# A change to a kernel

A Trainium2 kernel in Tile for eight cores. Each change is traced through the code before it is run; then its result is given, and at the end why.

## The reference

~~~python
import numpy as np
import jax
import jax.numpy as jnp
def _softmax(x, axis=-1):
    return jax.nn.softmax(x, axis=axis)
def _gelu(x):
    return jax.nn.gelu(x, approximate=True)
def _silu(x):
    return jax.nn.silu(x)
def _sigmoid(x):
    return jax.nn.sigmoid(x)
def _layernorm(x, axis=-1, eps=1e-05):
    m = jnp.mean(x, axis=axis, keepdims=True)
    v = jnp.var(x, axis=axis, keepdims=True)
    return (x - m) / jnp.sqrt(v + eps)
def _scatter_add(tgt, idx, src, axis=0):
    return tgt.at[idx].add(src)
def _segment_sum(src, seg, n):
    return jax.ops.segment_sum(src, seg, n)
kernel_name = 'mk_adj_resnorm_d4_adj_r2_22e05a'
def setup_float32(seed: int=0):
    np.random.seed(seed)
    _w = jnp.asarray
    def _rec_inputs():
        import jax
        import jax.numpy as jnp
        _gk = jax.random.key(0)
        x = -0.0005207 + 1.001 * jax.random.normal(jax.random.fold_in(_gk, 1), (4096, 128), jnp.float32)
        _w = (1.0 + jnp.arange(4096, dtype=jnp.float32)) ** (-0.5)
        _w = _w / _w.mean()
        _pij = jnp.clip(0.000976562 * _w[:, None] * _w[None, :], 0.0, 1.0)
        _a = jax.random.uniform(jax.random.fold_in(_gk, 2), (4096, 4096)) < _pij
        _a = jnp.logical_or(_a, jnp.eye(4096, dtype=bool))
        _af = _a.astype(jnp.float32)
        _af = _af * jax.random.uniform(jax.random.fold_in(_gk, 3), (4096, 4096), jnp.float32, 0.05, 1)
        adj = _af
        return (x, adj)
    x, adj = _rec_inputs()
    def _L0_gnn_setup():
        import jax, jax.numpy as jnp
        import numpy as np
        key = jax.random.key(0)
        k1, k2, k3, k4 = jax.random.split(key, 4)
        n, in_dim, out_dim = (8192, 128, 128)
        h = jax.random.normal(k1, (n, in_dim), dtype=jnp.float32)
        adj = jax.random.uniform(k2, (n, n), dtype=jnp.float32)
        W_self = jax.random.normal(k3, (in_dim, out_dim), dtype=jnp.float32) * (1.0 / np.sqrt(in_dim))
        W_neigh = jax.random.normal(k4, (in_dim, out_dim), dtype=jnp.float32) * (1.0 / np.sqrt(in_dim))
        return {'h': h, 'adj': adj, 'W_self': W_self, 'W_neigh': W_neigh}
    _L0_gnn_all = _L0_gnn_setup()
    _L0_gnn_in = {k: v for k, v in _L0_gnn_all.items() if k in ('W_self', 'W_neigh')}
    del _L0_gnn_all
    def _L1_gnn_setup():
        import jax, jax.numpy as jnp
        import numpy as np
        N = 8192
        F_IN = 128
        F_OUT = 128
        key = jax.random.key(0)
        k1, k2, k3, k4 = jax.random.split(key, 4)
        features = jax.random.normal(k1, (N, F_IN), dtype=jnp.float32)
        adj = jax.random.uniform(k2, (N, N), dtype=jnp.float32)
        kernel = jax.random.normal(k3, (F_IN, F_OUT), dtype=jnp.float32) * 0.02
        bias = jax.random.normal(k4, (F_OUT,), dtype=jnp.float32) * 0.02
        return {'features': features, 'adj': adj, 'kernel': kernel, 'bias': bias}
    _L1_gnn_all = _L1_gnn_setup()
    _L1_gnn_in = {k: v for k, v in _L1_gnn_all.items() if k in ('kernel', 'bias')}
    del _L1_gnn_all
    def _L2_gnn_setup():
        import jax, jax.numpy as jnp
        import numpy as np
        N = 4096
        D = 128
        key = jax.random.key(0)
        kx, ka, kw1, kw2 = jax.random.split(key, 4)
        x = jax.random.normal(kx, (N, D), dtype=jnp.float32)
        A = jax.random.uniform(ka, (N, N), dtype=jnp.float32)
        s = 0.05
        W1 = jax.random.normal(kw1, (D, D), dtype=jnp.float32) * s
        b1 = jnp.zeros((D,), dtype=jnp.float32)
        W2 = jax.random.normal(kw2, (D, D), dtype=jnp.float32) * s
        b2 = jnp.zeros((D,), dtype=jnp.float32)
        return {'x': x, 'A': A, 'W1': W1, 'b1': b1, 'W2': W2, 'b2': b2}
    _L2_gnn_all = _L2_gnn_setup()
    _L2_gnn_in = {k: v for k, v in _L2_gnn_all.items() if k in ('W1', 'b1', 'W2', 'b2')}
    del _L2_gnn_all
    def _L3_gnn_setup():
        import jax, jax.numpy as jnp
        import numpy as np
        N = 8192
        U = 128
        AVG_DEGREE = 32
        key = jax.random.key(0)
        kx, ka, kw = jax.random.split(key, 3)
        x = jax.random.normal(kx, (N, U), dtype=jnp.float32)
        adj = (jax.random.uniform(ka, (N, N)) < AVG_DEGREE / N).astype(jnp.float32)
        W = jax.random.normal(kw, (U, U), dtype=jnp.float32) * 0.05
        b = jnp.zeros((U,), dtype=jnp.float32)
        return {'x': x, 'adj': adj, 'W': W, 'b': b}
    _L3_gnn_all = _L3_gnn_setup()
    _L3_gnn_in = {k: v for k, v in _L3_gnn_all.items() if k in ('W', 'b')}
    del _L3_gnn_all
    return {'x': x, 'adj': adj, 'L0_gnn_W_self': _L0_gnn_in['W_self'], 'L0_gnn_W_neigh': _L0_gnn_in['W_neigh'], 'L1_gnn_kernel': _L1_gnn_in['kernel'], 'L1_gnn_bias': _L1_gnn_in['bias'], 'L2_gnn_W1': _L2_gnn_in['W1'], 'L2_gnn_b1': _L2_gnn_in['b1'], 'L2_gnn_W2': _L2_gnn_in['W2'], 'L2_gnn_b2': _L2_gnn_in['b2'], 'L3_gnn_W': _L3_gnn_in['W'], 'L3_gnn_b': _L3_gnn_in['b']}
def reference_float32(x, adj, L0_gnn_W_self, L0_gnn_W_neigh, L1_gnn_kernel, L1_gnn_bias, L2_gnn_W1, L2_gnn_b1, L2_gnn_W2, L2_gnn_b2, L3_gnn_W, L3_gnn_b):
    import jax
    import jax.numpy as jnp
    def _L0_gnn_ref(h, adj, W_self, W_neigh):
        import jax, jax.numpy as jnp
        import numpy as np
        deg = jnp.clip(jnp.sum(adj, axis=1, keepdims=True), 1.0)
        h_neigh = adj @ h / deg
        return h @ W_self + h_neigh @ W_neigh
    def _L1_gnn_ref(features, adj, kernel, bias):
        import jax, jax.numpy as jnp
        import numpy as np
        N = 8192
        F_IN = 128
        F_OUT = 128
        xw = features @ kernel
        out = adj @ xw
        return jax.nn.relu(out + bias)
    def _L2_gnn_ref(x, A, W1, b1, W2, b2):
        import jax, jax.numpy as jnp
        import numpy as np
        N = 4096
        D = 128
        h = jax.nn.relu(jnp.matmul(A, jnp.matmul(x, W1)) + b1)
        h = jax.nn.relu(jnp.matmul(A, jnp.matmul(h, W2)) + b2)
        return h
    def _L3_gnn_ref(x, adj, W, b):
        import jax, jax.numpy as jnp
        import numpy as np
        N = 8192
        U = 128
        AVG_DEGREE = 32
        adj = jax.lax.stop_gradient(adj)
        neigh1 = adj @ x
        x1 = jax.nn.swish(neigh1 @ W + b)
        neigh2 = adj @ x1
        x2 = jax.nn.swish(neigh2 @ W + b)
        return x2
    x = _layernorm(x + _L0_gnn_ref(x, adj, L0_gnn_W_self, L0_gnn_W_neigh), axis=-1)
    x = _layernorm(x + _L1_gnn_ref(x, adj, L1_gnn_kernel, L1_gnn_bias), axis=-1)
    x = _layernorm(x + _L2_gnn_ref(x, adj, L2_gnn_W1, L2_gnn_b1, L2_gnn_W2, L2_gnn_b2), axis=-1)
    x = _layernorm(x + _L3_gnn_ref(x, adj, L3_gnn_W, L3_gnn_b), axis=-1)
    return x
_drawn_inputs = setup_float32
def setup_float32(seed=0):
    import zlib
    import numpy as np
    out = dict(_drawn_inputs(seed))
    spreads = {'L2_gnn_b1': (0.0, 0.1), 'L2_gnn_b2': (0.0, 0.1), 'L3_gnn_b': (0.0, 0.1)}
    factors = {}
    for name, (base, spread) in spreads.items():
        noise = np.random.default_rng([zlib.crc32(name.encode()), seed]).standard_normal(out[name].shape)
        drawn = base * np.exp(spread * noise) if base else spread * noise
        out[name] = jnp.asarray(drawn.astype(out[name].dtype))
    for name, factor in factors.items():
        out[name] = (out[name] * factor).astype(out[name].dtype)
    return out
def setup_inputs():
    return {k: jnp.asarray(v).astype(jnp.bfloat16) for k, v in setup_float32(0).items()}
def reference(**inputs):
    out = reference_float32(**{k: v.astype(jnp.float32) for k, v in inputs.items()})
    return jax.tree.map(lambda v: v.astype(jnp.bfloat16), out)
~~~

## The kernel

This version passes the check below.

~~~python
from concourse import mybir
import concourse.bass as bass
from concourse.masks import make_identity
F32 = mybir.dt.float32
BF = mybir.dt.bfloat16
ALU = mybir.AluOpType
ACTF = mybir.ActivationFunctionType
ET = mybir.EngineType
GROUPS = [list(range(8))]
QUARTERS = [(0, 0), (1, 0), (2, 0), (3, 0), (0, 1), (1, 1), (2, 1), (3, 1), (0, 2), (1, 2), (0, 3), (1, 3), (2, 2), (2, 3), (3, 2), (3, 3)]
LOADS = [("A", *e) for e in QUARTERS]
for _before, _load in (((0, 3), ("own",)), ((0, 3), ("W", "L0_gnn_W_self")), ((0, 3), ("W", "L0_gnn_W_neigh")), ((2, 0), ("X", 0)), ((2, 1), ("X", 1)), ((1, 2), ("X", 2)), ((2, 2), ("X", 3))):
    LOADS.insert(LOADS.index(("A", *_before)), _load)
def input_shard_spec():
    return {"adj": (("core_a", "core_b", "hbm"), None)}
def kernel(tc, ins, outs):
    nc = tc.nc
    out = outs[0]
    x, adj = ins["x"], ins["adj"]
    WN = ["L0_gnn_W_neigh", "L1_gnn_kernel", "L2_gnn_W1", "L2_gnn_W2", "L3_gnn_W", "L3_gnn_W"]
    BN = [None, "L1_gnn_bias", "L2_gnn_b1", "L2_gnn_b2", "L3_gnn_b", "L3_gnn_b"]
    with tc.sbuf_pool(name="sb", bufs=1) as pool, tc.psum_pool(name="ps", bufs=1) as pp:
        A = [[pool.tile([128, 1024], BF, name=f"A{t}_{g}") for g in range(4)] for t in range(4)]
        X = pool.tile([128, 8, 2, 256], BF, name="X")
        own = pool.tile([128, 2, 256], BF, name="own")
        W = {n: pool.tile([128, 128], BF, name=n) for n in WN[:5] + ["L0_gnn_W_self"]}
        B = {n: pool.tile([128, 128], BF, name=n) for n in BN[1:5]}
        def load_a(t, g):
            u, v = t // 2, t % 2
            src = adj[u * 256:(u + 1) * 256, g * 1024:(g + 1) * 1024].rearrange("(p v) j -> p v j", v=2)
            nc.sync.dma_start(out=A[t][g][:], in_=src[:, v, :])
        def load_x(g):
            src = x[g * 1024:(g + 1) * 1024, :].rearrange("(r u p v) d -> p r u (v d)", r=2, u=2, p=128)
            nc.sync.dma_start(out=X[:, g * 2:g * 2 + 2, :, :], in_=src)
        def load_w(n):
            nc.sync.dma_start(out=W[n][:], in_=ins[n][:, :])
        def load_b(n):
            nc.sync.dma_start(out=B[n][:], in_=ins[n].rearrange("(o d) -> o d", o=1).broadcast_to([128, 128]))
        with tc.manual_schedule(engines={ET.SP}):
            for e in LOADS:
                if e[0] == "own":
                    rank = nc.sync.partition_id()
                    nc.sync.dma_start(out=own[:], in_=x[bass.ds(rank * 512, 512), :].rearrange("(u p v) d -> p u (v d)", u=2, p=128))
                elif e[0] == "A":
                    load_a(*e[1:])
                elif e[0] == "X":
                    load_x(e[1])
                else:
                    load_w(e[1])
            for q in range(1, 5):
                load_w(WN[q])
                load_b(BN[q])
        idf = pool.tile([128, 128], F32, name="idf")
        warm = pool.tile([128, 512], BF, name="warm")
        idb = pool.tile([128, 128], BF, name="idb")
        eps = pool.tile([128, 1], F32, name="eps")
        expo = pool.tile([128, 1], F32, name="expo")
        dummy = pool.tile([128, 2], F32, name="dummy")
        with tc.manual_schedule(engines={ET.DVE, ET.Activation}):
            nc.vector.memset(warm[:], 0.0)
            nc.vector.memset(eps[:], 1e-5)
            nc.vector.memset(expo[:], -0.5)
            nc.scalar.activation(out=dummy[:, 0:1], in_=eps[:], func=ACTF.Sqrt)
            make_identity(nc, idf[:])
            nc.vector.tensor_copy(idb[:], idf[:])
        AT = pool.tile([128, 16, 512], F32, name="AT")
        ATb = AT[:].bitcast(BF).rearrange("p g (i two) -> p g two i", two=2)
        H = [[pool.tile([128, 8, 128], BF, name=f"H{q}_{t}") for t in range(4)] for q in range(5)]
        HO = [pool.tile([128, 8, 2, 128], BF, name=f"HO{u}") for u in range(2)]
        junk = pool.tile([128, 1024], BF, name="junk")
        junk2 = pool.tile([128, 1024], BF, name="junk2")
        degp = pool.tile([128, 4, 4], F32, name="degp")
        deg = pool.tile([128, 4], F32, name="deg")
        z2 = pool.tile([128, 4, 128], F32, name="z2")
        xT = pool.tile([128, 4, 128], BF, name="xT")
        tp = [pp.tile([128, 512], F32, name=f"tp{i}") for i in range(3)]
        yps = [pp.tile([128, 512], F32, name=f"y{i}") for i in range(4)]
        misc = pp.tile([128, 512], F32, name="misc")
        resid = [None] * 4
        clock = [0]
        events = []
        def at(delay, fn):
            events.append((clock[0] + delay, len(events), fn))
        fired = set()
        def advance(n):
            clock[0] += n
            while True:
                due = sorted(e for e in ((d, i) for d, i, _ in events) if e[0] <= clock[0] and e[1] not in fired)
                if not due:
                    return
                fired.add(due[0][1])
                events[due[0][1]][2]()
        shared = [t[:] for row in H for t in row] + [t[:] for t in HO]
        with tc.collective(replica_groups=GROUPS, shared_outs=shared, sems=8) as cc:
            def send(q, t, src):
                dst, buf = (H[q][t][:], H[q][t]) if q < 5 else (HO[t // 2][:, :, t % 2, :], HO[t // 2])
                sem = cc.sems[q % 2 * 4 + t]
                inc = cc.remote_dma_broadcast_einops(dst, src[:], remote_sem=sem, repeat="R p f -> S p R f")
                cc.wait_inc(sem, inc, acquire=[dst])
            def mm(q, t, r, b, start, stop):
                u, v = t // 2, t % 2
                lhs = X[:, r, u, v * 128:(v + 1) * 128] if q == 0 else H[q - 1][t][:, r, :]
                nc.tensor.matmul(yps[b][:, 0:128], lhs, ATb[:, r * 2 + u, v, b * 128:(b + 1) * 128], start=start, stop=stop)
                advance(1)
            def finish(q, t):
                yt = pool.tile([128, 128], BF, name=f"yt{q}_{t}")
                nc.scalar.copy(yt[:], yps[t][:, 0:128])
                z = yps[t][:, 128:256] if q == 0 else (tp + [misc])[t][:, 0:128]
                o = pool.tile([128, 128], BF, name=f"o{q}_{t}")
                s = pool.tile([128, 128], F32, name=f"s{q}_{t}")
                mv = pool.tile([128, 2], F32, name=f"mv{q}_{t}")
                sd = pool.tile([128, 1], F32, name=f"sd{q}_{t}")
                bias_on_pe = (q, t) in ((1, 0), (5, 2), (5, 3))
                bias_on_dve = q > 0 and not bias_on_pe
                pool_rstd = q == 5 or q == 0 and t < 2
                st = pool.tile([128, 6], F32, name=f"st{q}_{t}")
                zb = pool.tile([128, 128], F32, name=f"zb{q}_{t}")
                zz = zb[:] if bias_on_dve else z
                def project():
                    if bias_on_pe:
                        nc.tensor.matmul(z, idb[:], B[BN[q]][:], start=True, stop=False)
                        clock[0] += 1
                    nc.tensor.matmul(z, yt[:], W[WN[q]][:], start=not bias_on_pe, stop=True)
                    clock[0] += 1
                def bias():
                    nc.vector.tensor_tensor(out=zb[:], in0=z, in1=B[BN[q]][:], op=ALU.add)
                def act():
                    if q == 2:
                        nc.vector.tensor_scalar(out=o[:], in0=zz, scalar1=0.0, scalar2=None, op0=ALU.max)
                    elif q == 4:
                        nc.scalar.activation(out=o[:], in_=zz, func=ACTF.Silu)
                    elif q == 5:
                        nc.scalar.activation(out=zb[:], in_=zz, func=ACTF.Silu)
                def add():
                    if q == 0:
                        nc.vector.scalar_tensor_tensor(out=s[:], in0=zz, scalar=deg[:, t:t + 1], in1=z2[:, t, :], op0=ALU.mult, op1=ALU.add)
                    elif q == 5:
                        nc.vector.tensor_tensor(out=s[:], in0=zb[:], in1=resid[t][:], op=ALU.add)
                    else:
                        nc.vector.scalar_tensor_tensor(out=s[:], in0=zz, scalar=0.0, in1=resid[t][:], op0=ALU.max, op1=ALU.add)
                def stats():
                    nc.vector.bn_stats(st[:], s[:])
                def aggr():
                    nc.vector.bn_aggr(mv[:], st[:])
                def rstd1():
                    if pool_rstd:
                        nc.vector.tensor_scalar(out=mv[:, 1:2], in0=mv[:, 1:2], scalar1=1e-5, scalar2=None, op0=ALU.add)
                        nc.gpsimd.tensor_tensor(out=sd[:], in0=mv[:, 1:2], in1=expo[:], op=ALU.pow)
                    else:
                        nc.scalar.activation(out=sd[:], in_=mv[:, 1:2], func=ACTF.Sqrt, bias=eps[:])
                def rstd2():
                    nc.vector.reciprocal(out=sd[:], in_=sd[:])
                def norm():
                    nc.vector.tensor_scalar(out=o[:], in0=s[:], scalar1=mv[:, 0:1], scalar2=sd[:], op0=ALU.subtract, op1=ALU.mult)
                    resid[t] = o
                    if q == 5 and t == 3:
                        nc.vector.tensor_copy(HO[0][:, 4, 0, 0:1], HO[0][:, 4, 0, 0:1])
                wait = 4 if (q, t) == (0, 2) else 0
                steps = [(8 + wait, project)]
                c = 11 + (8 if (q, t) == (0, 1) else wait)
                if bias_on_dve:
                    steps.append((c, bias))
                    c += 5
                if q in (2, 4, 5):
                    steps.append((c, act))
                    c += 4
                if q not in (2, 4):
                    steps += [(c, add), (c + 5, stats), (c + 10, aggr), (c + 13, rstd1)]
                    c += 18
                    if not pool_rstd:
                        steps.append((c, rstd2))
                        c += 3
                    else:
                        c += 9 if q == 5 else 10
                    steps.append((c, norm))
                    c += 6
                if (q, t) == (0, 2):
                    steps[1:] = [(15, add), (20, stats), (31, aggr), (32, rstd1), (42, rstd2), (45, norm)]
                    c = 50
                if q in (1, 3):
                    k = 5 if bias_on_dve else 0
                    steps[1:] = [(14 + k, add), (19 + k, stats), (24 + k, aggr), (27 + k, rstd1), (32 + k, rstd2), (36 + k, norm)]
                    if bias_on_dve:
                        steps.append((14, bias))
                    c = 41 + k
                steps.append((c, lambda: send(q, t, o)))
                for d, fn in steps:
                    at(d, fn)
            with tc.manual_schedule(engines={ET.PE, ET.Activation, ET.DVE, ET.Pool}):
                for k in range(6):
                    nc.tensor.matmul(misc[:], warm[:, 0:128], warm[:], start=True, stop=True)
                made = [0]
                def transp(t, g):
                    pt = tp[made[0] % 3]
                    made[0] += 1
                    Af = A[t][g][:].bitcast(F32)
                    for i in range(4):
                        nc.tensor.transpose(pt[:, i * 128:(i + 1) * 128], Af[:, i * 128:(i + 1) * 128], idf[:])
                        advance(2)
                    nc.scalar.copy(AT[:, g * 4:(g + 1) * 4, t * 128:(t + 1) * 128], pt[:].rearrange("p (k i) -> p k i", k=4))
                def row_sums(t, g):
                    nc.vector.tensor_scalar(out=junk[:], in0=A[t][g][:], scalar1=1.0, scalar2=None,
                                            op0=ALU.mult, op1=ALU.add, accum_out=degp[:, t, g:g + 1])
                def row_sums_act(t, g):
                    nc.scalar.activation(out=junk2[:], in_=A[t][g][:], func=ACTF.Copy, accum_out=degp[:, t, g:g + 1])
                def degree(t, start, step):
                    d = deg[:, t:t + 1]
                    at(start, lambda: nc.vector.reduce_sum(out=d, in_=degp[:, t, :], axis=mybir.AxisListType.X))
                    at(start + step, lambda: nc.vector.tensor_scalar(out=d, in0=d, scalar1=1.0, scalar2=None, op0=ALU.max))
                    at(start + 2 * step, lambda: nc.vector.reciprocal(out=d, in_=d))
                def mm0(t, g):
                    for i in range(4):
                        ru = g * 4 + i
                        for v in range(2):
                            mm(0, (ru % 2) * 2 + v, ru // 2, t, start=(ru == 0 and v == 0), stop=(ru == 15 and v == 1))
                    if g == 3:
                        finish(0, t)
                xTp = misc[:].bitcast(BF)[:, 0:512]
                def own_t(*_):
                    for k in range(4):
                        u, v = k // 2, k % 2
                        nc.tensor.transpose(xTp[:, k * 128:(k + 1) * 128], own[:, u, v * 128:(v + 1) * 128], idb[:])
                    nc.scalar.copy(xT[:].rearrange("p k i -> p (k i)"), xTp)
                def own_z(*_):
                    for k in range(4):
                        nc.tensor.matmul(misc[:, k * 128:(k + 1) * 128], xT[:, k, :], W["L0_gnn_W_self"][:], start=True, stop=True)
                    nc.vector.tensor_tensor(out=z2[:].rearrange("p k d -> p (k d)"), in0=misc[:], in1=own[:].rearrange("p u f -> p (u f)"), op=ALU.add)
                emit = {"T": transp, "M": mm0, "S": row_sums, "R": row_sums_act, "X": own_t, "Z": own_z}
                degrees = {"D0": (0, 0, 0), "D1": (1, 0, 4), "D2": (2, 1, 4), "D3": (3, 1, 8)}
                plan = ("T0 T1 S0 M0 T2 S1 M1 T3 S2 M2 T4 S3 M3 T5 S4 M4 T6 S5 M5 T7 S6 M6 T8 S7 M7 T9 S8 M8 X S9 T10 M9 S10 D0 Z T11 S11 M10 D1 "
                        "T12 M11 T13 M12 R12 S13 T14 S14 D2 T15 M13 S15 D3 M14 M15")
                for step in plan.split():
                    if step in degrees:
                        degree(*degrees[step])
                        advance(0)
                    else:
                        emit[step[0]](*(QUARTERS[int(step[1:])] if len(step) > 1 else ()))
                for q in range(1, 6):
                    if q == 4:
                        at(44, lambda: nc.scalar.activation(out=dummy[:, 1:2], in_=eps[:], func=ACTF.Silu))
                    order = [(0, 0), (0, 1), (0, 2), (0, 3), (1, 0)]
                    if q == 1:
                        order += [(1, 1), (1, 2), (2, 0), (2, 1, 0, 4), (3, 0), (2, 1, 4, 8), (3, 1), (2, 2), (3, 2)]
                    elif q in (2, 4):
                        order += [(1, 1), (1, 2), (2, 0), (2, 1), (3, 0), (3, 1), (2, 2), (3, 2)]
                    else:
                        order += [(2, 0), (3, 0), (1, 1), (2, 1), (3, 1), (1, 2), (2, 2), (3, 2)]
                    order += [(1, 3), (2, 3), (3, 3)]
                    for k, b, *part in order:
                        for r in range(*(part or (8,))):
                            mm(q, k, r, b, start=(k == 0 and r == 0), stop=(k == 3 and r == 7))
                        if k == 3:
                            finish(q, b)
                while len(fired) < len(events):
                    advance(4)
        dst = out.rearrange("(r u p v) d -> p r u (v d)", r=8, u=2, p=128)
        for u, r0, r1 in ((0, 0, 4), (0, 4, 8), (1, 0, 8)):
            nc.sync.dma_start(out=dst[:, r0:r1, u, :], in_=HO[u][:, r0:r1, :, :].rearrange("p r v d -> p r (v d)"))
~~~

## The check

Each version is built for the chip and then run in the instruction-level simulator with its race detector on. The run must end, and the outputs must be finite and agree with the reference within bounds. A version can fail by a data race, a semaphore race, a deadlock, NaN or inf, wrong values, a read of memory that it has not written, or a refusal by the build. The simulator fills memory that was never written with NaN and refuses most reads of bytes that still belong to an earlier tile. Tile gives a tile its slot at its first write; tiles of one tag take their slots in the order in which the code first writes them, while other ready work may be reordered; a deadlock over slots is found when the kernel is built. The race detector takes semaphore waits and drains, with what follows from them, as order. Queue order serves between TensorE's matmuls and transposes, except in the row-tile case below; on another engine it does not order a compute instruction's write after an earlier compute instruction's read, whatever the distance. It also counts as data races, when nothing orders them, two engines on one PSUM bank and 32-partition quadrant, reads included; two matmuls from different row tiles of one tiling mode into one bank and quadrant; and two Pool instructions in which different Q7 cores both read or both write the same 16 partitions, the cores being counted from each operand's start partition. A wait on an engine's compute instruction covers its earlier compute instructions. Most reads of SBUF or PSUM bytes last written under another tensor's name are refused, padding included.

## Change 1, to the kernel above

~~~diff
--- before.py
+++ after.py
@@ -69,7 +69,7 @@
         HO = [pool.tile([128, 8, 2, 128], BF, name=f"HO{u}") for u in range(2)]
         junk = pool.tile([128, 1024], BF, name="junk")
         junk2 = pool.tile([128, 1024], BF, name="junk2")
-        degp = pool.tile([128, 4, 4], F32, name="degp")
+        degp = pool.tile([128, 4, 5], F32, name="degp")
         deg = pool.tile([128, 4], F32, name="deg")
         z2 = pool.tile([128, 4, 128], F32, name="z2")
         xT = pool.tile([128, 4, 128], BF, name="xT")
@@ -156,7 +156,7 @@
                     if q == 5 and t == 3:
                         nc.vector.tensor_copy(HO[0][:, 4, 0, 0:1], HO[0][:, 4, 0, 0:1])
                 wait = 4 if (q, t) == (0, 2) else 0
-                steps = [(8 + wait, project)]
+                steps = [(7 if (q, t) == (1, 0) else 8 + wait, project)]
                 c = 11 + (8 if (q, t) == (0, 1) else wait)
                 if bias_on_dve:
                     steps.append((c, bias))
@@ -179,7 +179,9 @@
                     c = 50
                 if q in (1, 3):
                     k = 5 if bias_on_dve else 0
-                    steps[1:] = [(14 + k, add), (19 + k, stats), (24 + k, aggr), (27 + k, rstd1), (32 + k, rstd2), (36 + k, norm)]
+                    if (q, t) == (1, 1):
+                        k += 1
+                    steps[1:] = [(14 + k, add), (19 + k, stats), (24 + k, aggr), (27 + k, rstd1), (32 + k, rstd2), ((36 if t else 33) + k, norm)]
                     if bias_on_dve:
                         steps.append((14, bias))
                     c = 41 + k
@@ -198,14 +200,18 @@
                         nc.tensor.transpose(pt[:, i * 128:(i + 1) * 128], Af[:, i * 128:(i + 1) * 128], idf[:])
                         advance(2)
                     nc.scalar.copy(AT[:, g * 4:(g + 1) * 4, t * 128:(t + 1) * 128], pt[:].rearrange("p (k i) -> p k i", k=4))
-                def row_sums(t, g):
-                    nc.vector.tensor_scalar(out=junk[:], in0=A[t][g][:], scalar1=1.0, scalar2=None,
+                def row_sums(t, g, lo=0):
+                    nc.vector.tensor_scalar(out=junk[:, lo:], in0=A[t][g][:, lo:], scalar1=1.0, scalar2=None,
                                             op0=ALU.mult, op1=ALU.add, accum_out=degp[:, t, g:g + 1])
-                def row_sums_act(t, g):
-                    nc.scalar.activation(out=junk2[:], in_=A[t][g][:], func=ACTF.Copy, accum_out=degp[:, t, g:g + 1])
+                def row_sums_act(t, g, hi=1024):
+                    col = g if hi == 1024 else 4
+                    nc.scalar.activation(out=junk2[:, 0:hi], in_=A[t][g][:, 0:hi], func=ACTF.Copy, accum_out=degp[:, t, col:col + 1])
+                def row_sums_both(t, g):
+                    row_sums(t, g, 512)
+                    row_sums_act(t, g, 512)
                 def degree(t, start, step):
                     d = deg[:, t:t + 1]
-                    at(start, lambda: nc.vector.reduce_sum(out=d, in_=degp[:, t, :], axis=mybir.AxisListType.X))
+                    at(start, lambda: nc.vector.reduce_sum(out=d, in_=degp[:, t, 0:5 if t == 3 else 4], axis=mybir.AxisListType.X))
                     at(start + step, lambda: nc.vector.tensor_scalar(out=d, in0=d, scalar1=1.0, scalar2=None, op0=ALU.max))
                     at(start + 2 * step, lambda: nc.vector.reciprocal(out=d, in_=d))
                 def mm0(t, g):
@@ -225,10 +231,10 @@
                     for k in range(4):
                         nc.tensor.matmul(misc[:, k * 128:(k + 1) * 128], xT[:, k, :], W["L0_gnn_W_self"][:], start=True, stop=True)
                     nc.vector.tensor_tensor(out=z2[:].rearrange("p k d -> p (k d)"), in0=misc[:], in1=own[:].rearrange("p u f -> p (u f)"), op=ALU.add)
-                emit = {"T": transp, "M": mm0, "S": row_sums, "R": row_sums_act, "X": own_t, "Z": own_z}
+                emit = {"T": transp, "M": mm0, "S": row_sums, "R": row_sums_act, "B": row_sums_both, "X": own_t, "Z": own_z}
                 degrees = {"D0": (0, 0, 0), "D1": (1, 0, 4), "D2": (2, 1, 4), "D3": (3, 1, 8)}
                 plan = ("T0 T1 S0 M0 T2 S1 M1 T3 S2 M2 T4 S3 M3 T5 S4 M4 T6 S5 M5 T7 S6 M6 T8 S7 M7 T9 S8 M8 X S9 T10 M9 S10 D0 Z T11 S11 M10 D1 "
-                        "T12 M11 T13 M12 R12 S13 T14 S14 D2 T15 M13 S15 D3 M14 M15")
+                        "T12 M11 T13 M12 R12 S13 T14 S14 D2 T15 M13 B15 D3 M14 M15")
                 for step in plan.split():
                     if step in degrees:
                         degree(*degrees[step])
~~~

### Trace

1. The diff, in its order.
 - `degp` grows from `[128, 4, 4]` to `[128, 4, 5]`, F32 in SBUF.
 - `project` for (1,0) moves from delay 8 to 7. It writes PSUM `tp[0][:, 0:128]`.
 - For q in (1,3), (1,1) gets `k += 1`, and `norm` for t = 0 moves from `36 + k` to `33 + k`. This affects `sd`, `mv`, `s`, `o` and the time of `send`.
 - `row_sums` gains `lo` and `row_sums_act` gains `hi`. `row_sums_both` runs both on halves. They touch `junk`, `junk2`, `A` and `degp`.
 - `reduce_sum` reads five columns for t = 3 and four otherwise.
 - `emit` gains "B", and the plan's S15 becomes B15.

2. Which bytes does B15 cover? `QUARTERS[15]` is (3,3), so `row_sums(3, 3, 512)` takes `A[3][3][:, 512:]` into `degp[:, 3, 3:4]`, and `row_sums_act(3, 3, 512)` takes `A[3][3][:, 0:512]` with `col = 4` into `degp[:, 3, 4:5]`. Together they cover 1024 columns once each. `junk[:, 512:]` and `junk2[:, 0:512]` match their inputs at 512 elements.

3. Is every column that the reductions read written beforehand?
 - Quarters with t = 3 have indices 3, 7, 14 and 15. S3 writes column 0, S7 column 1, S14 column 2, and B15 columns 3 and 4. D3 then reads `0:5`, and its first event is set after B15 has been emitted.
 - For t = 2 the indices are 2, 6, 12, 13. S2, S6, R12 and S13 write columns 0 to 3. R12 uses the default `hi`, so `col = g = 2`. D2 reads `0:4`.
 - t = 0 (indices 0, 4, 8, 10) and t = 1 (1, 5, 9, 11) likewise fill four columns before D0 and D1.
 - `degp[:, 0:3, 4]` stays NaN but falls outside `0:4`. The slice `0:5 if t == 3 else 4` parses as 0 up to the conditional value, so only t = 3 reaches column 4.

4. Can the two halves race with each other or with the reader? The DVE and ACT accumulators write different 4-byte words, and both engines only read `A[3][3]`. `reduce_sum` on DVE depends on an ACT write in column 4; the tile access is emitted earlier, so a cross-engine wait is generated from it, as for R12's column in D2. `junk2` now has a second writer, but both are on ACT and nothing reads it; the write-after-write is tracked on the tile.

5. Are the operands legal? The Trainium skill's ScalarE pages say that the accumulator output sums fp32 results along the free dim. Starting `junk` at byte 1024 keeps 2-byte alignment, and `degp` words are 4-byte aligned. The row grows from 64 to 80 bytes per partition, so the space growth is negligible.

6. Does D3 still finish before its user? D3's events fall at +1, +9 and +17. M14 and M15 emit 8 matmuls each, so `finish(0, 3)` comes at about +16, and its `add`, at delay 11, at about +27. The reciprocal precedes it. B15 itself does not advance the clock, so the q = 0 emission is otherwise unchanged. In particular the q = 0 projections into `yps` keep their place relative to the q = 1 groups, so no new `start=True` clears bits inside an open group.

7. Is `project` for (1,0) at delay 7 safe? `bias_on_pe` holds for (1,0), so it emits `matmul(z, idb, B, start=True, stop=False)` and then the `yt` matmul with `start=False`, back to back with no `advance` between. Bank `tp[0]` was last used by transpose 15 (15 % 3 = 0), whose ACT copy was emitted long before. `yt` is copied in `finish`, ahead of the event. The group in `yps[1]` that is split into r 0..4 and 4..8 lives in another bank, so one step earlier disturbs nothing.

8. Does the new delay for `norm` overtake a producer? Run the lists by hand.
 - (1,0): k = 0, so project 7, add 14, stats 19, aggr 24, rstd1 27, rstd2 32, norm 33, send 41.
 - (1,1): k = 6, so bias 14, add 20, stats 25, aggr 30, rstd1 33, rstd2 38, norm 42, send 47.
 - (3,0): k = 5, so bias 14, add 19, stats 24, aggr 29, rstd1 32, rstd2 37, norm 38, send 46.
 - (3,1), (1,2) and similar keep the old delays.
`advance` sorts due events by time and then index, so even a clock jump from `project` fires 32 before 33. `steps[1:] = ...` keeps `project` first. Reciprocal and norm are now adjacent on DVE with `sd` as a pointer scalar; the Trainium skill's VectorE page warns that such a same-engine read is stale without a semaphore. `sd` is a tracked tile, and its semaphore is generated; adjacency costs time only.

9. Does a later `send` leave a consumer emitted before its producer? In q = 1, counting from `finish(1, 0)`: 4 + 8 matmuls lead to `finish(1, 1)` at 12, then 16 to `finish(1, 2)` at 28, then 24 to `finish(1, 3)` at 52. Sends fall near 41, 12 + 47 = 59, 28 + 46 = 74 and 52 + 46 = 98. In q = 2, `H[1][0]` is first read at about 52, `H[1][1]` after 32 more at 84, `H[1][2]` at 108 and `H[1][3]` at 124. The projections' extra ticks are only a few and shift both sides. The tightest gap is 41 against 52, and its send did not move. Send order stays t = 0, 1, 2, 3, so the use of `cc.sems[q % 2 * 4 + t]` keeps its sequence, and each `wait_inc` is still emitted with its send.

10. Does `resid` stay right? `resid[0]` is set in `norm(1, 0)`, earlier than before, and its old value was taken by `add(1, 0)` at 14. The next reader is `add(3, 0)`, far later. `o`, `s` and `mv` have names per (q, t), so no slot is shared.

11. Weighing: no fault was found. The riskiest new access is column 4 of `degp` for t = 3, written by ACT and read by DVE. It is closed by `row_sums_act(t, g, 512)` being emitted before D3 and by the slice that confines column 4 to t = 3. The second risk, `norm` at 33, is closed by `rstd2` at 32. A pass is forecast.

Verdict before the run: it passes the check (chance of passing: 93 in 100).

### Result

The version passed the check.

## Why change 1 passed

A near version gave wrong values:

~~~text
AssertionError: relative error 4.121359e-01 > 2e-2
assert 0.4121359178201257 < 0.02
~~~

From that version to this one:

~~~diff
--- before.py
+++ after.py
@@ -182,5 +182,5 @@
                     if (q, t) == (1, 1):
                         k += 1
-                    steps[1:] = [(14 + k, add), (19 + k, stats), (24 + k, aggr), (27 + k, rstd1), (32 + k, rstd2), (36 + k if t else 33, norm)]
+                    steps[1:] = [(14 + k, add), (19 + k, stats), (24 + k, aggr), (27 + k, rstd1), (32 + k, rstd2), ((36 if t else 33) + k, norm)]
                     if bias_on_dve:
                         steps.append((14, bias))
~~~

The easiest place to break is the moved `norm` for t = 0. `sd` is one tile used twice: `rstd1` writes `Sqrt` of the variance plus eps into it, `rstd2` turns that into the reciprocal in place, and `norm` multiplies by it. The order comes only from the delays, because `advance` emits due events sorted by time and then index. This rule comes from the code.

This version writes `(36 if t else 33) + k`. For (1,0), k = 0, so `rstd2` is at 32 and `norm` at 33. For (3,0), `bias_on_dve` makes k = 5, so they are at 37 and 38.

The near version wrote `36 + k if t else 33`, which Python reads as `(36 + k) if t else 33`. Only (3,0) differs: `norm` at 33 falls after `rstd1` at 32 and before `rstd2` at 37. `norm` then multiplies by the standard deviation instead of its reciprocal, and that `o` becomes `resid[0]` and is sent into `H[3][0]`. Tile keeps the emitted order, so the result is finite and wrong, matching the relative error of 0.412.

The other new read, `degp` column 4, is confined to t = 3 by `0:5 if t == 3 else 4` and is filled by B15 before D3.

On a chip. No chip run of this version is shown, and a pass in the simulator leaves that open.

The trace in hindsight. The forecast was right. Step 8 decided it: its list for (3,0), `rstd2` 37 and `norm` 38, is exactly the order that the near version breaks. Step 11 ranked column 4 of `degp` above the `norm` delay and quoted only the (1,0) pair, 32 and 33, though the near version's fault lies in (3,0). The pass settles in the simulator the doubts over the split row sums, the earlier `project` of (1,0) and the later send of (1,1). Step 9 counted only the sends of q = 1; for q = 3 the send of (3,0), at 46, also comes before `H[3][0]` is read, 72 matmul ticks after `finish(3, 0)`.

To carry over. When a delay in a list of timed emissions is made conditional, work out the expression's precedence for every pair that takes the branch, with its own offset, and check that each in-place update of a shared tile is still emitted before its reader.
